# A change to a kernel

A Trainium2 kernel in Tile for eight cores. Each change is traced through the code before it is run; then its result is given, and at the end why.

## The inputs

From the reference program:

~~~python
kernel_name = 'mk_seq_postln_d1_jaxref_r4_cfb98f'
_drawn_inputs = setup_float32
def setup_float32(seed: int=0):
    np.random.seed(seed)
    _w = jnp.asarray
    def _L0_attn_setup():
        import jax, jax.numpy as jnp
        import numpy as np
        B, T, C = (8, 512, 256)
        key = jax.random.key(0)
        ks = jax.random.split(key, 5)
        s_in = 1.0 / np.sqrt(C)
        s3 = 1.0 / np.sqrt(3 * C)
        return {'x': jax.random.normal(ks[0], (B, T, C), dtype=jnp.float32), 'w_attn': jax.random.normal(ks[1], (C, 3 * C), dtype=jnp.float32) * s_in, 'b_attn': jnp.zeros((3 * C,), dtype=jnp.float32), 'w_proj': jax.random.normal(ks[2], (C, C), dtype=jnp.float32) * s_in, 'b_proj': jnp.zeros((C,), dtype=jnp.float32)}
    _L0_attn_in = _L0_attn_setup()
    def _L0_ffn_setup():
        import jax, jax.numpy as jnp
        import numpy as np
        CAPACITY_RATIO = 0.75
        key = jax.random.key(0)
        k1, k2, k3 = jax.random.split(key, 3)
        B, L, D = (4, 2048, 256)
        x = jax.random.normal(k1, (B, L, D), dtype=jnp.float32)
        w_router = jax.random.normal(k2, (D,), dtype=jnp.float32) * 0.02
        w_block = jax.random.normal(k3, (D, D), dtype=jnp.float32) * 0.02
        return {'x': x, 'w_router': w_router, 'w_block': w_block}
    _L0_ffn_in = _L0_ffn_setup()
    _d = {'L0_attn_x': _L0_attn_in['x'], 'L0_attn_w_attn': _L0_attn_in['w_attn'], 'L0_attn_b_attn': _L0_attn_in['b_attn'], 'L0_attn_w_proj': _L0_attn_in['w_proj'], 'L0_attn_b_proj': _L0_attn_in['b_proj'], 'L0_ffn_w_router': _L0_ffn_in['w_router'], 'L0_ffn_w_block': _L0_ffn_in['w_block']}
    _x0 = _d['L0_attn_x']
    _d['L0_attn_x'] = jax.random.normal(jax.random.fold_in(jax.random.key(0), 1), (2, 4096, 256), dtype=_x0.dtype)
    del _x0
    return _d
def setup_float32(seed=0):
    import zlib
    import numpy as np
    out = dict(_drawn_inputs(seed))
    spreads = {'L0_attn_b_attn': (0.0, 0.1), 'L0_attn_b_proj': (0.0, 0.1)}
    factors = {}
    for name, (base, spread) in spreads.items():
        noise = np.random.default_rng([zlib.crc32(name.encode()), seed]).standard_normal(out[name].shape)
        drawn = base * np.exp(spread * noise) if base else spread * noise
        out[name] = jnp.asarray(drawn.astype(out[name].dtype))
    for name, factor in factors.items():
        out[name] = (out[name] * factor).astype(out[name].dtype)
    return out
def setup_inputs():
    return {k: jnp.asarray(v).astype(jnp.bfloat16) for k, v in setup_float32(0).items()}
~~~

## The kernel

This version passes the check below.

~~~python
from concourse import mybir, bass
import concourse.tile as tile
from concourse.libnrt import PhysicalAddress, logical_to_physical_core_id
from concourse.kernels.custom_comms.operand import get_peer_info
F32 = mybir.dt.float32
BF = mybir.dt.bfloat16
I32 = mybir.dt.int32
A = mybir.AluOpType
AF = mybir.ActivationFunctionType
ET = mybir.EngineType
AX = mybir.AxisListType
GROUPS = [list(range(8))]
KSEL = 3072
NOUT = 4096 - KSEL
NT = (2, 4, 4)
EPS = 1e-5
VW = 260
GC = 0.044715
GK = 0.7978845608028654
SAFE = 55.0
def input_shard_spec():
    return {}
def _phys(arm, r):
    p = logical_to_physical_core_id(arm.logical - arm.logical % 8 + r, arm.node_id_4, trn_type="TRN2")
    return PhysicalAddress.from_phys(p, node_id=arm.node_id_4) if isinstance(p, int) else p
def kernel(tc, ins, outs):
    nc = tc.nc
    x = ins["L0_attn_x"]
    out = outs[0]
    w_attn, b_attn = ins["L0_attn_w_attn"], ins["L0_attn_b_attn"]
    w_proj, b_proj = ins["L0_attn_w_proj"], ins["L0_attn_b_proj"]
    w_r, w_b = ins["L0_ffn_w_router"], ins["L0_ffn_w_block"]
    V, S, G, T = nc.vector, nc.scalar, nc.gpsimd, nc.tensor
    with tc.sbuf_pool(name="const", bufs=1) as cp, \
            tc.sbuf_pool(name="pp", bufs=4) as pp, tc.sbuf_pool(name="cmp", bufs=12) as cmp_, tc.sbuf_pool(name="cmq", bufs=6) as cmq, \
            tc.sbuf_pool(name="wk", bufs=2) as wk, tc.sbuf_pool(name="w1", bufs=1) as w1, \
            tc.psum_pool(name="psS", bufs=3) as psS, \
            tc.psum_pool(name="psC", bufs=1) as psC, \
            tc.psum_pool(name="psA", bufs=2) as psA, \
            tc.psum_pool(name="psM", bufs=1) as psM, \
            tc.manual_schedule():
        pid = nc.sync.partition_id()
        wqk_in = cp.tile([128, 2, 512], BF, name="wqk_in")
        wv_in = cp.tile([128, 2, 256], BF, name="wv_in")
        wp = cp.tile([128, 2, 256], BF, name="wp")
        wblk = cp.tile([128, 2, 256], BF, name="wblk")
        bq = cp.tile([128, 2], BF, name="bq")
        bv = cp.tile([128, 2], BF, name="bv")
        bp = cp.tile([1, 256], BF, name="bp")
        wr = cp.tile([1, 256], BF, name="wr")
        xc = [cp.tile([128, 4, 256], BF, name=f"xc{b}") for b in range(2)]
        xo = [cp.tile([128, 4, 256], BF, name=f"xo{b}") for b in range(2)]
        wa3 = w_attn.rearrange("(h p) n -> p h n", p=128)
        xc_view = [x[b].rearrange("(g r p) c -> r p g c", g=4, r=8, p=128) for b in range(2)]
        xo_view = [x[b].rearrange("(g p r) c -> r p g c", g=4, p=128, r=8) for b in range(2)]
        def ld(t, view):
            nc.sync.dma_start(out=t[:], in_=view[bass.ds(pid, 1)].rearrange("r p g c -> p (r g) c"))
        S.dma_start(out=wqk_in[:], in_=wa3[:, :, 0:512])
        ld(xc[0], xc_view[0])
        ld(xo[0], xo_view[0])
        S.dma_start(out=wv_in[:], in_=wa3[:, :, 512:768])
        nc.sync.dma_start(out=wp[:], in_=w_proj.rearrange("(h p) n -> p h n", p=128))
        ld(xc[1], xc_view[1])
        S.dma_start(out=bq[:], in_=b_attn[0:256].rearrange("(h p) -> p h", p=128))
        S.dma_start(out=bv[:], in_=b_attn[512:768].rearrange("(h p) -> p h", p=128))
        ld(xo[1], xo_view[1])
        S.dma_start(out=bp[:], in_=b_proj.rearrange("(o n) -> o n", o=1))
        nc.sync.dma_start(out=wr[:], in_=w_r.rearrange("(o n) -> o n", o=1))
        nc.sync.dma_start(out=wblk[:], in_=w_b.rearrange("(h p) n -> p h n", p=128))
        onesb = cp.tile([128, 128], BF, name="onesb")
        V.memset(onesb[:], 1.0)
        ident = cp.tile([128, 128], BF, name="ident")
        G.affine_select(ident[:], onesb[:], [[-1, 128]], A.is_equal, 0.0, base=0, channel_multiplier=1)
        ones32 = cp.tile([128, 128], F32, name="ones32")
        V.memset(ones32[:], 1.0)
        halfb = cp.tile([128, 1], BF, name="halfb")
        V.memset(halfb[:], 0.5)
        pidv = V.partition_id()
        rtab = cp.tile([128, 8], F32, name="rtab")
        G.iota(rtab[:], [[1, 8]], base=0, channel_multiplier=0, allow_small_or_imprecise_dtypes=True)
        rcol = cp.tile([128, 1], F32, name="rcol")
        V.tensor_copy(rcol[:], rtab[:, bass.ds(pidv, 1)])
        ident32 = cp.tile([128, 128], F32, name="ident32")
        G.affine_select(ident32[:], ones32[:], [[-1, 128]], A.is_equal, 0.0, base=0, channel_multiplier=1)
        mhalf = cp.tile([128, 2], F32, name="mhalf")
        V.memset(mhalf[:], -0.5)
        PB = [cp.tile([128, 4, 128], BF, name=f"PB{i}") for i in range(2)]
        mio = w1.tile([128, 4, 64], F32, name="big2")
        G.iota(mio[:], [[-128, 4], [8, 64]], base=0, channel_multiplier=-1, allow_small_or_imprecise_dtypes=True)
        riota = cp.tile([128, 128], F32, name="riota")
        G.iota(riota[:], [[1, 128]], base=0, channel_multiplier=-8, allow_small_or_imprecise_dtypes=True)
        kio = {}
        for n in (2, 4):
            kio[n] = cp.tile([128, n], F32, name=f"kio{n}")
            G.iota(kio[n][:], [[1, n]], base=1, channel_multiplier=n, allow_small_or_imprecise_dtypes=True)
        phalf = cp.tile([128, 1], F32, name="phalf")
        G.memset(phalf[:], 0.5)
        lim = {}
        for n in (2, 4):
            lim[n] = cp.tile([128, n], F32, name=f"lim{n}")
            G.memset(lim[n][:, 0:n // 2], NOUT + 0.75)
            G.memset(lim[n][:, n // 2:n], 2.0 * (NOUT + 0.75) - 4096.0)
        gtab = cp.tile([128, 4], F32, name="gtab")
        G.iota(gtab[:], [[1024, 4]], base=0, channel_multiplier=0, allow_small_or_imprecise_dtypes=True)
        for t in PB:
            G.memset(t[:], 0.0)
        XT = [cp.tile([128, 4, 8, 256], BF, name=f"XT{b}") for b in range(2)]
        VX = [cp.tile([128, 4, 8, VW], BF, name=f"VX{b}") for b in range(2)]
        nmall = [cp.tile([128, 8, 1], F32, name=f"nmall{b}") for b in range(2)]
        vo = [cp.tile([128, 4, VW], BF, name=f"vo{b}") for b in range(2)]
        xcT = [cp.tile([128, 4, 2, 128], BF, name=f"xcT{b}") for b in range(2)]
        xoT = [cp.tile([128, 2, 512], BF, name=f"xoT{b}") for b in range(2)]
        GT = [cp.tile([128, 2, 512], BF, name=f"GT{b}") for b in range(2)]
        xn2 = cp.tile([128, 2, 4], F32, name="xn2")
        nm = cp.tile([128, 2], F32, name="nm")
        def xT(b, g, j, h):
            return XT[b][:, g, j, h * 128:(h + 1) * 128]
        slots = {"m": psM, "u": psM, "s": psS, "av": psA}
        def pt_(tag, shape, dt):
            return slots[tag].tile(shape, dt, name=tag)
        def evac(eng, o, i):
            V.tensor_copy(o, i) if eng == "v" else S.copy(o, i)
        def transp_c(b, gp, tag, eng):
            ps = pt_(tag, [128, 2, 2, 128], BF)
            for k in range(2):
                for h in range(2):
                    T.transpose(ps[:, k, h, :], xc[b][:, 2 * gp + k, h * 128:(h + 1) * 128], ident[:])
            evac(eng, xcT[b][:, 2 * gp:2 * gp + 2], ps[:])
        def transp_o(b, h, tag, eng):
            ps = pt_(tag, [128, 512], BF)
            for g in range(4):
                T.transpose(ps[:, g * 128:(g + 1) * 128], xo[b][:, g, h * 128:(h + 1) * 128], ident[:])
            evac(eng, xoT[b][:, h, :], ps[:])
        def make_G(b, ch, tag, eng):
            ps = pt_(tag, [128, 512], F32)
            for h in range(2):
                T.matmul(ps[:], wqk[:, h, ch * 128:(ch + 1) * 128], xoT[b][:, h, :], start=h == 0, stop=h == 1)
            if eng == "v":
                V.tensor_scalar(GT[b][:, ch, :], ps[:], gb[:, ch:ch + 1], None, A.add)
            else:
                S.activation(GT[b][:, ch, :], ps[:], AF.Identity, bias=gb[:, ch:ch + 1])
        def make_V(b, g, tag, eng):
            ps = pt_(tag, [128, 256], F32)
            for h in range(2):
                T.matmul(ps[:], xcT[b][:, g, h, :], wvp[:, h, :], start=h == 0, stop=False)
            T.matmul(ps[:], onesb[0:1, :], bias1[:], start=False, stop=True)
            evac(eng, vo[b][:, g, 0:256], ps[:])
        def norms(b, engs):
            for g in range(4):
                if engs[g] == "v":
                    junk = wk.tile([128, 256], BF, name="junk")
                    V.scalar_tensor_tensor(junk[:], xc[b][:, g, :], 1.0, xc[b][:, g, :], A.mult, A.mult, accum_out=xn2[:, b, g:g + 1])
                else:
                    junk = wk.tile([128, 256], F32, name="sq")
                    S.activation(junk[:], xc[b][:, g, :], AF.Square, accum_out=xn2[:, b, g:g + 1])
            V.tensor_reduce(nm[:, b:b + 1], xn2[:, b, :], axis=AX.X, op=A.max)
        def bcast(cc, k, dst, src, local=None):
            inc = cc.remote_dma_broadcast_einops(dst, src, remote_sem=cc.sems[k], local_sem=local, repeat="R p f -> S p R f")
            return (k, inc, dst)
        def send_xT(cc, k, b, g, local=None):
            return bcast(cc, k, XT[b][:, g], xcT[b][:, g, :, :].rearrange("p h n -> p (h n)"), local)
        def send_V(cc, k, b, g, local=None):
            return bcast(cc, k, VX[b][:, g], vo[b][:, g, :], local)
        def transpose_w(src, col0, tag, eng, name):
            t = pp.tile([128, 2, 256], BF, name="P")
            ps = pt_(tag, [128, 2, 256], BF)
            for dh in range(2):
                for ch in range(2):
                    T.transpose(ps[:, dh, ch * 128:(ch + 1) * 128], src[:, ch, col0 + dh * 128: col0 + dh * 128 + 128], ident[:])
            evac(eng, t[:], ps[:])
            return t
        def wprod(o, lT, r_, ch, tag, eng):
            ps = pt_(tag, [128, 256], F32)
            for dh in range(2):
                T.matmul(ps[:], lT[:, dh, ch * 128:(ch + 1) * 128], r_[:, dh, :], start=dh == 0, stop=dh == 1)
            evac(eng, o[:, ch, :], ps[:])
        ALL = [XT[0][:], VX[0][:], nmall[0][:], nmall[1][:]]
        mask = cp.tile([128, 4, 64], BF, name="mask")
        with tc.collective(replica_groups=GROUPS, shared_outs=ALL, sems=10) as cc:
            warm = psM.tile([128, 512], F32, name="m")
            for _ in range(26):
                T.matmul(warm[:, 0:128], onesb[:], onesb[:], start=True, stop=True)
            V.memset(vo[0][:, :, 256:VW], 1.0)
            V.memset(vo[1][:, :, 256:VW], 1.0)
            V.tensor_scalar(mask[:], mio[:], rcol[:, 0:1], 0.0, A.add, A.is_lt)
            V.tensor_scalar(mask[:], mask[:], -30000.0, None, A.mult)
            norms(0, "vvss")
            wqT = transpose_w(wqk_in, 0, "m", "v", "wqT")
            wkT = transpose_w(wqk_in, 256, "u", "s", "wkT")
            transp_c(0, 0, "av", "v")
            transp_c(0, 1, "av", "s")
            incs = [bcast(cc, 8, nmall[0][:], nm[:, 0:1])]
            incs.append(send_xT(cc, 0, 0, 0))
            incs.append(send_xT(cc, 1, 0, 1))
            wqk = cp.tile([128, 2, 256], BF, name="wqk")
            wprod(wqk, wqT, wkT, 0, "m", "v")
            wprod(wqk, wqT, wkT, 1, "u", "s")
            wvT = transpose_w(wv_in, 0, "s", "v", "wvT")
            gb = cp.tile([128, 2], F32, name="gb")
            ps = psS.tile([128, 2], F32, name="s")
            for ch in range(2):
                for dh in range(2):
                    T.matmul(ps[:, ch:ch + 1], wkT[:, dh, ch * 128:(ch + 1) * 128], bq[:, dh:dh + 1], start=dh == 0, stop=dh == 1)
            V.tensor_copy(gb[:], ps[:])
            transp_o(0, 0, "av", "v")
            transp_o(0, 1, "av", "s")
            ps = psM.tile([1, 256], F32, name="u")
            for dh in range(2):
                T.matmul(ps[:], bv[:, dh:dh + 1], wp[:, dh, :], start=dh == 0, stop=dh == 1)
            bias1 = cp.tile([1, 256], BF, name="bias1")
            V.tensor_tensor(bias1[:], ps[:], bp[:], A.add)
            wvp = cp.tile([128, 2, 256], BF, name="wvp")
            wprod(wvp, wvT, wp, 0, "m", "v")
            wprod(wvp, wvT, wp, 1, "u", "s")
            make_G(0, 0, "s", "v")
            make_G(0, 1, "s", "s")
            make_V(0, 0, "av", "v")
            make_V(0, 1, "av", "s")
            incs.append(send_V(cc, 4, 0, 0))
            incs.append(send_V(cc, 5, 0, 1))
            cat = [cp.tile([128, 2], F32, name=f"cat{b}") for b in range(2)]
            flags = [cp.tile([1, 1], I32, name=f"flag{b}") for b in range(2)]
            def g_norm(b):
                gsq = w1.tile([128, 2, 512], BF, name="big2")
                V.tensor_tensor(gsq[:], GT[b][:], GT[b][:], A.mult)
                yield
                ps = psM.tile([128, 4], F32, name="m")
                for g in range(4):
                    for h in range(2):
                        T.matmul(ps[:, g:g + 1], gsq[:, h, g * 128:(g + 1) * 128], onesb[:, 0:1], start=h == 0, stop=h == 1)
                V.tensor_reduce(cat[b][:, 0:1], ps[:], axis=AX.X, op=A.max)
                yield
            def x_norm(b):
                V.tensor_reduce(cat[b][:, 1:2], nmall[b][:, :, 0], axis=AX.X, op=A.max)
                yield
                ps = psM.tile([1, 2, 128], F32, name="m")
                for k in range(2):
                    T.matmul(ps[:, k, :], cat[b][:, k:k + 1], ident32[:], start=True, stop=True)
                xm = wk.tile([1, 2], F32, name="xm")
                V.tensor_reduce(xm[:], ps[:], axis=AX.X, op=A.max)
                V.tensor_scalar(flags[b][:], xm[:, 0:1], xm[:, 1:2], (SAFE * 16.0) ** 2, A.mult, A.is_gt)
                yield
            cc.wait_inc(cc.sems[8], incs[0][1], acquire=[nmall[0][:]])
            for _ in g_norm(0):
                pass
            for _ in x_norm(0):
                pass
            make_V(0, 2, "av", "s")
            make_V(0, 3, "av", "s")
            incs.append(send_xT(cc, 2, 0, 2))
            incs.append(send_V(cc, 6, 0, 2))
            incs.append(send_xT(cc, 3, 0, 3))
            incs.append(send_V(cc, 7, 0, 3))
            norms(1, "vvss")
            incs.append(bcast(cc, 9, nmall[1][:], nm[:, 1:2]))
            for k, inc, dst in incs[1:]:
                cc.wait_inc(cc.sems[k], inc, acquire=[dst])
        wrB = cp.tile([128, 256], F32, name="wrB")
        lo = cp.tile([128, 1], F32, name="lo")
        stp = cp.tile([128, len(NT)], F32, name="stp")
        def rows():
            wsum = cp.tile([1, 1], F32, name="wsum")
            wrc = cp.tile([1, 256], F32, name="wrc")
            V.tensor_reduce(wsum[:], wr[:], axis=AX.X, op=A.add)
            V.tensor_scalar(wsum[:], wsum[:], 1.0 / 256.0, None, A.mult)
            V.tensor_scalar(wrc[:], wr[:], wsum[:, 0:1], None, A.subtract)
            yield
            ps = psM.tile([128, 256], F32, name="m")
            T.matmul(ps[:], ones32[0:1, :], wrc[:], start=True, stop=True)
            S.copy(wrB[:], ps[:])
            yield
            junk = wk.tile([128, 256], BF, name="junk")
            wn = cp.tile([128, 1], F32, name="wn")
            V.scalar_tensor_tensor(junk[:], wrB[:], 1.0, wrB[:], A.mult, A.mult, accum_out=wn[:])
            G.tensor_tensor(wn[:], wn[:], phalf[:], A.pow)
            G.tensor_scalar(lo[:], wn[:], -16.05, None, A.mult)
            f = 2.0 * 16.05
            for k, n in enumerate(NT):
                f /= 128.0 * n
                G.tensor_scalar(stp[:, k:k + 1], wn[:], f, None, A.mult)
            yield
        def slow(b):
            ri3 = w1.tile([128, 8, 128], F32, name="big1")
            for R in range(8):
                V.tensor_scalar(ri3[:, R, :], riota[:], 128.0 * R, None, A.add)
            with tc.For_i(0, 4) as g:
                mo = wk.tile([128, 1], F32, name="mo")
                acc = w1.tile([128, 257], F32, name="acc")
                V.memset(mo[:], -1e30)
                V.memset(acc[:], 0.0)
                with tc.For_i(0, 4) as gp:
                    thr = wk.tile([128, 1], F32, name="thr")
                    V.tensor_tensor(thr[:], gtab[:, bass.ds(g, 1)], gtab[:, bass.ds(gp, 1)], A.subtract)
                    V.tensor_tensor(thr[:], thr[:], rcol[:], A.add)
                    am = w1.tile([128, 8, 128], F32, name="big2")
                    V.tensor_scalar(am[:], ri3[:], thr[:, 0:1], -1e30, A.is_gt, A.mult)
                    for hf in range(2):
                        ps = psS.tile([128, 4, 128], F32, name="s")
                        for h in range(2):
                            T.matmul(ps[:], GT[b][:, h, bass.ds(g * 128, 128)],
                                     XT[b][:, bass.ds(gp, 1), 4 * hf:4 * hf + 4, h * 128:(h + 1) * 128].rearrange("p o r n -> p (o r) n"),
                                     start=h == 0, stop=h == 1)
                        V.tensor_tensor(am[:, 4 * hf:4 * hf + 4, :], ps[:], am[:, 4 * hf:4 * hf + 4, :], A.add)
                    mn = wk.tile([128, 1], F32, name="mn")
                    V.tensor_reduce(mn[:], am[:], axis=AX.XY, op=A.max)
                    V.tensor_tensor(mn[:], mn[:], mo[:], A.max)
                    nmx = wk.tile([128, 1], F32, name="nmx")
                    V.tensor_scalar(nmx[:], mn[:], -1.0 / 16.0, None, A.mult)
                    al = wk.tile([128, 1], F32, name="al")
                    S.activation(al[:], mo[:], AF.Exp, bias=nmx[:, 0:1], scale=1.0 / 16.0)
                    V.tensor_copy(mo[:], mn[:])
                    Pr = w1.tile([128, 8, 128], BF, name="Pr")
                    S.activation(Pr[:], am[:], AF.Exp, bias=nmx[:, 0:1], scale=1.0 / 16.0)
                    pt = psM.tile([128, 8, 128], BF, name="m")
                    for R in range(8):
                        T.transpose(pt[:, R, :], Pr[:, R, :], ident[:])
                    Pk = w1.tile([128, 8, 128], BF, name="Pk")
                    V.tensor_copy(Pk[:], pt[:])
                    av = psA.tile([128, 512], F32, name="av")
                    for R in range(8):
                        T.matmul(av[:, 0:257], Pk[:, R, :], VX[b][:, bass.ds(gp, 1), R, 0:257].rearrange("p o n -> p (o n)"),
                                 start=R == 0, stop=R == 7, skip_group_check=True)
                    V.scalar_tensor_tensor(acc[:], acc[:], al[:, 0:1], av[:, 0:257], A.mult, A.add)
                rs_ = wk.tile([128, 1], F32, name="rDs")
                V.reciprocal(rs_[:], acc[:, 256:257])
                xbg = xo[b][:, bass.ds(g, 1), :].rearrange("p o n -> p (o n)")
                V.scalar_tensor_tensor(xbg, acc[:, 0:256], rs_[:, 0:1], xbg, A.mult, A.add)
            V.memset(GT[b][:], 0.0)
            V.memset(VX[b][:].rearrange("p g r n -> p (g r) n")[:, :, 0:256], 0.0)
        def guard(b):
            fv = nc.values_load(flags[b][0:1, 0:1], min_val=0, max_val=1)
            with tc.If(fv > 0):
                slow(b)
        def prep1():
            def alt():
                return "m" if ulock[0] else "u"
            yield from rows()
            transp_c(1, 0, "m", "v")
            transp_c(1, 1, alt(), "s")
            yield
            transp_o(1, 0, "m", "v")
            transp_o(1, 1, alt(), "s")
            yield
            make_V(1, 0, "m", "v")
            make_V(1, 1, alt(), "s")
            yield
            make_V(1, 2, "m", "v")
            make_V(1, 3, alt(), "s")
            yield
            make_G(1, 0, "m", "v")
            make_G(1, 1, alt(), "s")
            yield
            with tc.collective(replica_groups=GROUPS, shared_outs=[XT[1][:], VX[1][:]], sems=10) as cc:
                loc = cc.sems[9]
                inc = []
                for g in range(4):
                    inc += [send_xT(cc, g, 1, g, loc), send_V(cc, 4 + g, 1, g, loc)]
                for k, n_, dst in inc:
                    cc.wait_inc(cc.sems[k], n_, acquire=[dst])
            sent1.append((cc, loc, len(inc)))
            yield from g_norm(1)
            yield from x_norm(1)
        sent1 = []
        ulock = [False]
        rb = [[cp.tile([128, 8, 256], BF, name=f"rb{b}{g}") for g in range(4)] for b in range(2)]
        hh = [[cp.tile([128, 256], F32, name=f"hh{b}{g}") for g in range(4)] for b in range(2)]
        yu = [[cp.tile([128, 256], F32, name=f"yu{b}{g}") for g in range(4)] for b in range(2)]
        dz = hh
        row = [cp.tile([128, 512], F32, name=f"row{b}") for b in range(2)]
        SETS = [(0, 2), (2, 3), (3, 4)]
        sc0 = cp.tile([128, 4], F32, name="sc0")
        sc1 = [cp.tile([128, z - a], F32, name=f"sc1{k}") for k, (a, z) in enumerate(SETS)]
        sx = [cp.tile([128, 8, z - a], F32, name=f"sx{k}") for k, (a, z) in enumerate(SETS)]
        sel = [cp.tile([128, 4], F32, name=f"sel{b}") for b in range(2)]
        ffn_done = [0, 0]
        npb = [0]
        pcn = psC.tile([128, 4], F32, name="c")
        ncount = [0]
        r2s = [cp.tile([128, 4], F32, name=f"r2s{b}") for b in range(2)]
        rowd = [0, 0]
        def emit_S(grp):
            b, g, kind, gp, j0 = grp
            ps = psS.tile([128, 4, 128], F32, name="s")
            q0 = g * 128
            if kind == "B":
                P = PB[npb[0] % 2]
                npb[0] += 1
                for j in range(4):
                    for h in range(2):
                        T.matmul(ps[:, j, 0:64], xT(b, gp, j0 + j, h), GT[b][:, h, q0 + 64:q0 + 128], start=h == 0 and j == 0, stop=False, skip_group_check=True)
                T.matmul(ps[:, :, 0:64], ident[:], mask[:], start=False, stop=True, skip_group_check=True)
                S.activation(P[:, :, 64:128], ps[:, :, 0:64], AF.Exp, scale=1.0 / 16.0)
                return P
            P = pp.tile([128, 4, 128], BF, name="P")
            for j in range(4):
                for h in range(2):
                    T.matmul(ps[:, j, :], xT(b, gp, j0 + j, h), GT[b][:, h, q0:q0 + 128], start=h == 0 and j == 0, stop=kind == "F" and j == 3 and h == 1, skip_group_check=True)
            if kind == "A":
                T.matmul(ps[:, :, 0:64], ident[:], mask[:], start=False, stop=True, skip_group_check=True)
            S.activation(P[:], ps[:], AF.Exp, scale=1.0 / 16.0)
            return P
        avt = {}
        def emit_AV(grp, P, first, last):
            b, g, kind, gp, j0 = grp
            if first:
                avt[b, g] = psA.tile([128, 512], F32, name="av")
            for j in range(4):
                T.matmul(avt[b, g][:, 0:257], P[:, j, :], VX[b][:, gp, j0 + j, 0:257], start=first and j == 0, stop=last and j == 3, skip_group_check=True)
        gens = []
        def post(b, g):
            av = avt[b, g]
            e = [k for k, (a, z) in enumerate(SETS) if a <= g < z][0]
            scg = sc1[e][:, g - SETS[e][0]:g - SETS[e][0] + 1] if b else sc0[:, g:g + 1]
            rD = wk.tile([128, 1], F32, name="rD")
            V.reciprocal(rD[:], av[:, 256:257])
            h_ = hh[b][g]
            V.scalar_tensor_tensor(h_[:], av[:, 0:256], rD[:, 0:1], xo[b][:, g, :], A.mult, A.add)
            bs = wk.tile([128, 6], F32, name="bs")
            mv = wk.tile([128, 2], F32, name="mv")
            V.bn_stats(bs[:], h_[:])
            junk = wk.tile([128, 256], BF, name="junk")
            dot = wk.tile([128, 1], F32, name="dot")
            V.scalar_tensor_tensor(junk[:], h_[:], 1.0, wrB[:], A.mult, A.mult, accum_out=dot[:])
            V.bn_aggr(mv[:], bs[:])
            vv = wk.tile([128, 2], F32, name="vv")
            V.tensor_scalar(vv[:, 0:1], mv[:, 1:2], EPS, None, A.add)
            V.tensor_scalar(vv[:, 1:2], mv[:, 1:2], (4.0 + EPS) / 4.0, EPS * EPS / 4.0, A.mult, A.add)
            rp = wk.tile([128, 2], F32, name="rp")
            nb = wk.tile([128, 2], F32, name="nb")
            G.tensor_tensor(rp[:], vv[:], mhalf[:], A.pow)
            G.tensor_tensor(scg, dot[:], rp[:, 0:1], A.mult)
            if b and g == SETS[e][1] - 1:
                gens.append(exch(e))
            elif not b and g == 3:
                gens.append(search())
            G.tensor_scalar(nb[:], rp[:], mv[:, 0:1], -1.0, A.mult, A.mult)
            r2 = r2s[b][:, g:g + 1]
            G.tensor_scalar(r2, rp[:, 0:1], 2.0, None, A.mult)
            yield
            yield
            yield
            x1b = wk.tile([128, 256], BF, name="x1b")
            S.activation(x1b[:], h_[:], AF.Identity, bias=nb[:, 0:1], scale=rp[:, 0:1])
            G.tensor_scalar(yu[b][g][:], h_[:], rp[:, 1:2], nb[:, 1:2], A.mult, A.add)
            yield
            yield
            pr = psM.tile([128, 128], F32, name="m")
            T.matmul(pr[:], scg.to_broadcast([128, 128]), ident32[:], start=True, stop=True)
            S.copy(row[b][:, g * 128:(g + 1) * 128], pr[:])
            rowd[b] += 1
            yield
            pt = psM.tile([128, 2, 128], BF, name="m")
            for h in range(2):
                T.transpose(pt[:, h, :], x1b[:, h * 128:(h + 1) * 128], ident[:])
            x1T = wk.tile([128, 2, 128], BF, name="x1T")
            V.tensor_copy(x1T[:], pt[:])
            yield
            yield
            while ulock[0]:
                yield
            ulock[0] = True
            u = psM.tile([128, 256], F32, name="u")
            for h in range(2):
                T.matmul(u[:], x1T[:, h, :], wblk[:, h, :], start=h == 0, stop=h == 1)
            sq = wk.tile([128, 256], F32, name="sq")
            S.activation(sq[:], u[:], AF.Square)
            yield
            V.scalar_tensor_tensor(sq[:], sq[:], 1.0 / GC, u[:], A.add, A.mult)
            yield
            th = sq
            S.activation(th[:], sq[:], AF.Tanh, scale=GK * GC)
            yield
            V.scalar_tensor_tensor(th[:], th[:], 1.0, u[:], A.add, A.mult)
            ulock[0] = False
            z = wk.tile([128, 256], F32, name="z")
            V.scalar_tensor_tensor(z[:], h_[:], r2, th[:], A.mult, A.add)
            bs2 = wk.tile([128, 6], F32, name="bs2")
            mv2 = wk.tile([128, 2], F32, name="mv2")
            V.bn_stats(bs2[:], z[:])
            V.bn_aggr(mv2[:], bs2[:])
            rz = wk.tile([128, 1], F32, name="rz")
            nz = wk.tile([128, 1], F32, name="nz")
            G.tensor_scalar(rz[:], mv2[:, 1:2], 4.0 * EPS, None, A.add)
            G.tensor_tensor(rz[:], rz[:], mhalf[:, 0:1], A.pow)
            G.tensor_scalar(nz[:], rz[:], mv2[:, 0:1], -1.0, A.mult, A.mult)
            yield
            yield
            yield
            ys = z
            S.activation(ys[:], z[:], AF.Identity, bias=nz[:, 0:1], scale=rz[:, 0:1])
            G.tensor_tensor(dz[b][g][:], ys[:], yu[b][g][:], A.subtract)
            ffn_done[b] += 1
        def drain1():
            if sent1:
                c1, loc, n = sent1.pop()
                c1.wait_inc(loc, n * nc.gpsimd.remote_dma_broadcast_local_sem_inc, acquire_for_writing=[xcT[1][:], vo[1][:]], block_collective=True)
        def search():
            while rowd[0] < 4:
                yield
            drain1()
            for k, n in enumerate(NT):
                st = stp[:, k:k + 1]
                thr = wk.tile([128, 4], F32, name="thr4")
                V.tensor_scalar(thr[:, 0:n], kio[n][:], st, lo[:, 0:1], A.mult, A.add)
                cl = wk.tile([128, 4], F32, name="cl")
                for c in range(n):
                    if c < n // 2:
                        cm = cmp_.tile([128, 512], BF, name="cmv")
                        V.tensor_scalar(cm[:], row[0][:], thr[:, c:c + 1], 0.0, A.is_lt, A.add, accum_out=cl[:, c:c + 1])
                    else:
                        cm = cmq.tile([128, 512], BF, name="cms")
                        S.activation(cm[:], row[0][:], AF.Sign, bias=thr[:, c:c + 1], scale=-1.0, accum_out=cl[:, c:c + 1])
                    if c % 2 == n // 2 - 1:
                        yield
                ca = cp.tile([128, 8, n], F32, name=f"ca{k}")
                with tc.collective(replica_groups=GROUPS, shared_outs=[ca[:]], sems=1) as cc:
                    inc = cc.remote_dma_broadcast_einops(ca[:], cl[:, 0:n], remote_sem=cc.sems[0], repeat="R p f -> S p R f")
                    cc.wait_inc(cc.sems[0], inc, acquire=[ca[:]])
                yield
                yield
                yield
                tot = wk.tile([128, 4], F32, name="tot")
                V.tensor_reduce(tot[:, 0:n], ca[:].rearrange("p r n -> p n r"), axis=AX.X, op=A.add)
                ok = wk.tile([128, 4], BF, name="ok")
                V.tensor_tensor(ok[:, 0:n], tot[:, 0:n], lim[n][:], A.is_lt)
                yield
                ps = psM.tile([128, 1], F32, name="m")
                for c in range(n):
                    T.matmul(ps[:], onesb[:], ok[:, c:c + 1], start=c == 0, stop=c == n - 1)
                V.scalar_tensor_tensor(lo[:], ps[:], st, lo[:], A.mult, A.add)
            V.tensor_scalar(sel[0][:], sc0[:], lo[:, 0:1], None, A.is_ge)
            while ffn_done[0] < 4:
                yield
            with tc.collective(replica_groups=GROUPS, shared_outs=[t[:] for t in rb[0]], sems=4, stream="send0") as cc:
                deliver(cc, cc.sems, 0)
            search_done[0] = True
        def deliver(cc, sems, b):
            ov = out[b].rearrange("(g p r) c -> g p r c", g=4, p=128)
            for g in range(4):
                V.scalar_tensor_tensor(rb[b][g][:, 0, :], dz[b][g][:], sel[b][:, g:g + 1], yu[b][g][:], A.mult, A.add)
            for arm in tc.SwitchCoreId([ET.Pool, ET.SP]):
                me = arm.logical % 8
                root = _phys(arm, 0)
                if me:
                    p = get_peer_info(arm.pa, root)
                    for g in range(4):
                        cc.remote_dma(rb[b][g][:, me], rb[b][g][:, 0], remote_sem=sems[g], pid=p.peer_pid,
                                      routing_id=p.peer_routing_id, dma_engine_mask=p.peer_dma_mask)
                else:
                    n = sum(bin(get_peer_info(_phys(arm, r), root).peer_dma_mask).count("1") for r in range(1, 8))
                    cc.wait_entry_barrier(synchronizes=[t[:] for t in rb[b]])
                    for g in range(4):
                        cc.wait_inc(sems[g], n, acquire=[rb[b][g][:]])
                        nc.sync.dma_start(out=ov[g], in_=rb[b][g][:])
        nhalf = [0.0] * 4
        def count(cms):
            for cm, w, lo_, hi_, k in cms:
                for i in range(k):
                    for n in range(lo_, hi_):
                        o = (i * (hi_ - lo_) + n - lo_) * 128
                        T.matmul(pcn[:, n:n + 1], cm[:, o:o + 128], w[:, 0:1], start=ncount[0] == 0, stop=True, skip_group_check=True)
                        ncount[0] += 1
        def cmp_cols(eng, e, c, k, lo_, hi_):
            sxe = sx[e][:].rearrange("p r n -> p (r n)")
            cm = (cmq if eng == "s" else cmp_).tile([128, 512], BF, name="cms" if eng == "s" else "cmv")
            w = (hi_ - lo_) * 128
            src = row[1][:, lo_ * 128:hi_ * 128]
            if eng == "s":
                S.activation(cm[:, 0:w], src, AF.Sign, bias=sxe[:, c:c + 1], scale=-1.0)
                for n in range(lo_, hi_):
                    nhalf[n] += 64.0
            elif k == 1:
                V.tensor_scalar(cm[:, 0:w], src, sxe[:, c:c + 1], None, A.is_lt)
            else:
                V.tensor_tensor(cm[:, 0:k * w].rearrange("p (k n) -> p k n", k=k), src[:, None, :].broadcast_to([128, k, w]),
                                sxe[:, c:c + k][:, :, None].broadcast_to([128, k, w]), A.is_lt)
            return (cm, halfb if eng == "s" else onesb, lo_, hi_, k)
        def compare(e, lo_, hi_, per, lag):
            pend = [None] * lag
            left = 8 * (SETS[e][1] - SETS[e][0])
            c = 0
            while c < left or any(pend):
                nxt = []
                done = pend.pop(0)
                if done:
                    count(done)
                for eng in per:
                    k = min(4 if eng == "t" else 1, left - c)
                    if k:
                        nxt.append(cmp_cols(eng, e, c, k, lo_, hi_))
                        c += k
                pend.append(nxt)
                yield
        set_done = [False] * 3
        def exch(e):
            drain1()
            last = e == 2
            if last:
                while not search_done[0]:
                    yield
            if not last:
                with tc.collective(replica_groups=GROUPS, shared_outs=[sx[e][:]], sems=1) as cc:
                    swap(cc, e)
                yield
                yield
                yield from ranks(e)
                return
            with tc.collective(replica_groups=GROUPS, shared_outs=[sx[e][:]] + [t[:] for t in rb[1]], sems=5, stream="send1") as cc:
                swap(cc, e)
                yield
                yield
                yield from ranks(e)
                while ffn_done[1] < 4:
                    yield
                for n in range(4):
                    V.tensor_scalar(sel[1][:, n:n + 1], pcn[:, n:n + 1], KSEL - 0.25 - nhalf[n], None, A.is_lt)
                deliver(cc, cc.sems[1:], 1)
        def swap(cc, e):
            inc = cc.remote_dma_broadcast_einops(sx[e][:], sc1[e][:], remote_sem=cc.sems[0], repeat="R p f -> S p R f")
            cc.wait_inc(cc.sems[0], inc, acquire=[sx[e][:]])
        def ranks(e):
            a, z = SETS[e]
            last = e == 2
            while rowd[1] < z:
                yield
            for p in range(e):
                while not set_done[p]:
                    yield
                yield from compare(p, a, z, ["t", "s", "s"], 3)
            if not last:
                yield
            yield from compare(e, 0, z, ["v"] * 5 + ["s"] * 3 if last else ["v", "v", "s"], 1 if last else 3)
            set_done[e] = True
        search_done = [False]
        def advance():
            for gen in list(gens):
                try:
                    next(gen)
                except StopIteration:
                    gens.remove(gen)
        groups = []
        for b in range(2):
            for g in range(4):
                groups += [(b, g, "A", g, 0), (b, g, "B", g, 4)] + [(b, g, "F", gp, j0) for gp in range(g) for j0 in (0, 4)]
        pend = []
        def run_AV():
            pg, pP, first, last = pend.pop(0)
            emit_AV(pg, pP, first, last)
            if last:
                gens.append(post(pg[0], pg[1]))
            advance()
        gens.append(prep1())
        for k, grp in enumerate(groups):
            if k == 0:
                guard(0)
            elif k == 19:
                guard(1)
            if len(pend) == 2:
                run_AV()
            P = emit_S(grp)
            pend.append((grp, P, k == 0 or groups[k - 1][:2] != grp[:2], k + 1 == len(groups) or groups[k + 1][:2] != grp[:2]))
        while pend:
            run_AV()
        while gens:
            advance()
~~~

## The check

Each version is built for the chip and then run in the instruction-level simulator with its race detector on. The run must end, and the outputs must be finite and agree with the reference within bounds. A version can fail by a data race, a semaphore race, a deadlock, NaN or inf, wrong values, a read of memory that it has not written, or a refusal by the build. The simulator fills memory that was never written with NaN and refuses most reads of bytes that still belong to an earlier tile. Tile gives a tile its slot at its first write; tiles of one tag take their slots in the order in which the code first writes them, while other ready work may be reordered; a deadlock over slots is found when the kernel is built. The race detector takes semaphore waits and drains, with what follows from them, as order. Queue order serves between TensorE's matmuls and transposes, except in the row-tile case below; on another engine it does not order a compute instruction's write after an earlier compute instruction's read, whatever the distance. It also counts as data races, when nothing orders them, two engines on one PSUM bank and 32-partition quadrant, reads included; two matmuls from different row tiles of one tiling mode into one bank and quadrant; and two Pool instructions in which different Q7 cores both read or both write the same 16 partitions, the cores being counted from each operand's start partition. A wait on an engine's compute instruction covers its earlier compute instructions. Most reads of SBUF or PSUM bytes last written under another tensor's name are refused, padding included.

## Change 1, to the kernel above

~~~diff
--- before.py
+++ after.py
@@ -439,15 +439,14 @@
             yield
             yield
             yield
+            pr = psM.tile([128, 128], F32, name="m")
+            T.matmul(pr[:], scg.to_broadcast([128, 128]), ident32[:], start=True, stop=True)
             x1b = wk.tile([128, 256], BF, name="x1b")
             S.activation(x1b[:], h_[:], AF.Identity, bias=nb[:, 0:1], scale=rp[:, 0:1])
-            G.tensor_scalar(yu[b][g][:], h_[:], rp[:, 1:2], nb[:, 1:2], A.mult, A.add)
-            yield
-            yield
-            pr = psM.tile([128, 128], F32, name="m")
-            T.matmul(pr[:], scg.to_broadcast([128, 128]), ident32[:], start=True, stop=True)
             S.copy(row[b][:, g * 128:(g + 1) * 128], pr[:])
             rowd[b] += 1
+            G.tensor_scalar(yu[b][g][:], h_[:], rp[:, 1:2], nb[:, 1:2], A.mult, A.add)
+            yield
             yield
             pt = psM.tile([128, 2, 128], BF, name="m")
             for h in range(2):
@@ -497,7 +496,6 @@
         def search():
             while rowd[0] < 4:
                 yield
-            drain1()
             for k, n in enumerate(NT):
                 st = stp[:, k:k + 1]
                 thr = wk.tile([128, 4], F32, name="thr4")
@@ -510,12 +508,9 @@
                     else:
                         cm = cmq.tile([128, 512], BF, name="cms")
                         S.activation(cm[:], row[0][:], AF.Sign, bias=thr[:, c:c + 1], scale=-1.0, accum_out=cl[:, c:c + 1])
-                    if c % 2 == n // 2 - 1:
-                        yield
-                ca = cp.tile([128, 8, n], F32, name=f"ca{k}")
-                with tc.collective(replica_groups=GROUPS, shared_outs=[ca[:]], sems=1) as cc:
-                    inc = cc.remote_dma_broadcast_einops(ca[:], cl[:, 0:n], remote_sem=cc.sems[0], repeat="R p f -> S p R f")
-                    cc.wait_inc(cc.sems[0], inc, acquire=[ca[:]])
+                yield
+                ca = cas[k]
+                swap(k, ca[:], cl[:, 0:n])
                 yield
                 yield
                 yield
@@ -531,10 +526,11 @@
             V.tensor_scalar(sel[0][:], sc0[:], lo[:, 0:1], None, A.is_ge)
             while ffn_done[0] < 4:
                 yield
-            with tc.collective(replica_groups=GROUPS, shared_outs=[t[:] for t in rb[0]], sems=4, stream="send0") as cc:
-                deliver(cc, cc.sems, 0)
-            search_done[0] = True
-        def deliver(cc, sems, b):
+            while not swapped[0]:
+                yield
+            deliver(0)
+        def deliver(b):
+            cc, sems = late[0], late[0].sems[6 + 4 * b:10 + 4 * b]
             ov = out[b].rearrange("(g p r) c -> g p r c", g=4, p=128)
             for g in range(4):
                 V.scalar_tensor_tensor(rb[b][g][:, 0, :], dz[b][g][:], sel[b][:, g:g + 1], yu[b][g][:], A.mult, A.add)
@@ -593,31 +589,21 @@
                 yield
         set_done = [False] * 3
         def exch(e):
-            drain1()
-            last = e == 2
-            if last:
-                while not search_done[0]:
-                    yield
-            if not last:
-                with tc.collective(replica_groups=GROUPS, shared_outs=[sx[e][:]], sems=1) as cc:
-                    swap(cc, e)
-                yield
-                yield
-                yield from ranks(e)
-                return
-            with tc.collective(replica_groups=GROUPS, shared_outs=[sx[e][:]] + [t[:] for t in rb[1]], sems=5, stream="send1") as cc:
-                swap(cc, e)
-                yield
-                yield
-                yield from ranks(e)
+            swap(3 + e, sx[e][:], sc1[e][:])
+            swapped[0] = e == 2
+            yield
+            yield
+            yield from ranks(e)
+            if e == 2:
                 while ffn_done[1] < 4:
                     yield
                 for n in range(4):
                     V.tensor_scalar(sel[1][:, n:n + 1], pcn[:, n:n + 1], KSEL - 0.25 - nhalf[n], None, A.is_lt)
-                deliver(cc, cc.sems[1:], 1)
-        def swap(cc, e):
-            inc = cc.remote_dma_broadcast_einops(sx[e][:], sc1[e][:], remote_sem=cc.sems[0], repeat="R p f -> S p R f")
-            cc.wait_inc(cc.sems[0], inc, acquire=[sx[e][:]])
+                deliver(1)
+        def swap(k, dst, src):
+            cc = late[0]
+            inc = cc.remote_dma_broadcast_einops(dst, src, remote_sem=cc.sems[k], repeat="R p f -> S p R f")
+            cc.wait_inc(cc.sems[k], inc, acquire=[dst])
         def ranks(e):
             a, z = SETS[e]
             last = e == 2
@@ -631,13 +617,16 @@
                 yield
             yield from compare(e, 0, z, ["v"] * 5 + ["s"] * 3 if last else ["v", "v", "s"], 1 if last else 3)
             set_done[e] = True
-        search_done = [False]
+        swapped = [False]
+        late = [None]
+        cas = [cp.tile([128, 8, n], F32, name=f"ca{k}") for k, n in enumerate(NT)]
         def advance():
             for gen in list(gens):
                 try:
                     next(gen)
                 except StopIteration:
                     gens.remove(gen)
+        KG = 19
         groups = []
         for b in range(2):
             for g in range(4):
@@ -647,19 +636,26 @@
             pg, pP, first, last = pend.pop(0)
             emit_AV(pg, pP, first, last)
             if last:
-                gens.append(post(pg[0], pg[1]))
+                gens.insert(0, post(pg[0], pg[1]))
             advance()
         gens.append(prep1())
-        for k, grp in enumerate(groups):
-            if k == 0:
-                guard(0)
-            elif k == 19:
-                guard(1)
+        def step(k):
+            grp = groups[k]
             if len(pend) == 2:
                 run_AV()
             P = emit_S(grp)
             pend.append((grp, P, k == 0 or groups[k - 1][:2] != grp[:2], k + 1 == len(groups) or groups[k + 1][:2] != grp[:2]))
-        while pend:
-            run_AV()
-        while gens:
-            advance()
+        guard(0)
+        for k in range(KG):
+            step(k)
+        guard(1)
+        drain1()
+        outs_late = [t[:] for t in cas + sx + rb[0] + rb[1]]
+        with tc.collective(replica_groups=GROUPS, shared_outs=outs_late, sems=14) as cc:
+            late[0] = cc
+            for k in range(KG, len(groups)):
+                step(k)
+            while pend:
+                run_AV()
+            while gens:
+                advance()
~~~

### Trace

1. Hunks in order.
- `post`: the `pr` matmul (psM tag "m") and `S.copy` into `row[b]` move two yields earlier; the Pool write of `yu` follows them. One yield fewer.
- `search`: `drain1()` goes; one yield per round; `ca` comes from `cas[k]`; the exchange goes through `swap(k, ...)`.
- `search` tail and `deliver`: no own collective; it waits for `swapped[0]`; semaphores are `late[0].sems[6 + 4 * b:10 + 4 * b]`.
- `exch`/`swap`: semaphores 3 to 5 of the late collective; `search_done` goes.
- Globals: `swapped`, `late`, `cas` (tiles of 8·n floats per partition), `KG = 19`.
- `run_AV`: `gens.insert(0, post(...))` in place of `gens.append`.
- Main loop: `step(k)`; `guard(1)`, `drain1()`, then one collective with 14 semaphores around the rest.

2. `post`, the moved `pr`. Is `scg` written before `T.matmul(pr[:], scg.to_broadcast(...), ident32[:])`? `G.tensor_tensor(scg, dot[:], rp[:, 0:1], A.mult)` is in the first segment of the same generator, three yields earlier. Tag "m" has one slot; `pr` is written and then read by `S.copy` before the next yield, so no other "m" tile comes between. `x1b` between them uses only SBUF. Closed.

3. Timetable of the groups. For b=0 the group counts are 2, 4, 6, 8, so the last groups are k = 1, 5, 11, 19; for b=1 they are 21, 25, 31, 39. `step(k)` runs the AV of group k-2. The post of (0,3) thus starts in step 21, and `search` after it, so `late[0]` is set before its first use. Closed.

4. `drain1()` after `guard(1)`: has `prep1` sent by then? Advances happen in steps 2 to 18, 17 in all. `prep1` yields 3 times in `rows` and 5 times after, and meets its collective in the 9th advance; `x_norm(1)` ends in the 12th. `sent1` is therefore filled, `flags[1]` is written before `guard(1)`, and no collective nests in the late one. Closed.

5. Semaphore indices: search 0 to 2, exch 3 to 5, deliver(0) 6 to 9, deliver(1) 10 to 13. These are 14 distinct ones, `sems=14`. Each sees one round. Closed. `wait_entry_barrier` is now called twice in one collective on the root; its inside is not printed, and nothing is claimed about it.

6. `cl` comes from `wk` with 2 slots, so round 2 rewrites round 0's source of a broadcast. Is that send finished? Round 2's `thr` depends on `lo`, that on `tot`, that on `cas[1]` after its `wait_inc`. Each peer issues its round 1 broadcast only after its own wait for round 0, so the arrival of all of round 1 follows the arrival of round 0 everywhere. By causality the source has been read. Closed.

7. `swapped[0] = e == 2`: exch 0 and 1 leave False, exch 2 sets True, and it is started last, by post (1,3). `search` then proceeds. No circular wait: exch(2) no longer waits for the search. `ranks` waits for `set_done[p]` of earlier sets only. Closed.

8. `ulock` under the reversed order. With post (0,3) starting at advance t=0, it takes `u` at 7 and releases at 10. Post (1,0), started at 2, tries at 9 and 10, runs before the older one, and takes the lock at 11. Post (1,1), started at 6, first tries at 13 and takes it at 15, after the release at 14. `x1T` has two slots: (1,1) writes its tile at 11, when (0,3) had its last read at 7. No third live tile. Closed.

9. `gens.insert(0, post(pg[0], pg[1]))` also puts a post ahead of `prep1`. Does any post read what `prep1` writes? The first segment of `post` contains `V.scalar_tensor_tensor(junk[:], h_[:], 1.0, wrB[:], A.mult, A.mult, accum_out=dot[:])`. The only write of `wrB` is `S.copy(wrB[:], ps[:])` in `rows()`, between the first and the second yield, reached through `yield from rows()` at the head of `prep1`.

10. By hand. `gens` is `[prep1]` before the loop.
- Steps 0 and 1: `pend` has fewer than two entries, so no `run_AV`.
- Step 2: `run_AV` pops group 0, `last` is False since group 1 is also (0,0). `advance()` runs `prep1` once: `wsum`, `wrc`, then the first yield. `wrB` is not written.
- Step 3: `run_AV` pops group 1, `last` is True since group 2 is (0,1). `gens` becomes `[post(0,0), prep1]`. `advance()` goes through `list(gens)` in order: post(0,0) first, which emits `reciprocal`, `h_`, `bn_stats` and then the read of `wrB[:]`. Only afterwards does `prep1` take its second step, with the matmul and `S.copy(wrB[:], ps[:])`.

With the former `append`, the list was `[prep1, post(0,0)]`, and the copy was emitted just ahead of the read in that same advance. The margin was zero advances, and the reversal uses it up.

11. Can something else save it? `tc.manual_schedule()` is on, and dependences follow the order of the code: a read before the first write gets no wait on the later write, but makes the later write wait on the read. `wrB = cp.tile(...)` is a fresh tile with no memset, no DMA and no write in `slow` or in the first collective. Its name is not shared. So the VectorE instruction has no producer for `wrB`: at that point the tile does not even have a first write.

12. Others that `prep1` feeds: `lo` and `stp` are written in its third advance and read by `search` much later; xT, VX and GT of batch 1 are read from `guard(1)` on. These close. Later posts, from (0,1) at the run of group 5, find `wrB` written. Only post(0,0) is hit.

13. Weighing. The late collective, its semaphores and the freed order of deliveries hold as far as the printed lines go. The certain fault is the read of `wrB` by post(0,0) one generator too early, on every core and every schedule. It is met either when the build looks for the tile's writer or when the simulator reads the unwritten bytes; the NaN in `dot` and `scg` would only be the consequence. The forecast is a refused read of memory that was never written.

Verdict before the run: it reads memory that it has not written, or goes out of bounds (chance of passing: 3 in 100).

### Result

The version read memory that it had not written, or went out of bounds.

~~~text
concourse.bass_interp.WorkerFailure: Worker process crashed during simulation: 2 (exit code 1), 3 (exit code 1), 4 (exit code 1), 5 (exit code 1), 6 (exit code 1), 7 (exit code 1)
Worker 2 raised RuntimeError: Attempt to read data for sbuf tensor wrB_407 (id: 74) accessed memory that's uninitialized
(The other workers' errors are in this exception's `raised`, and on stderr.)
~~~

## Trying a fix

Step 10 of the trace already found this fault. The refused read of sbuf tensor `wrB_407` (id 74), raised by worker 2, is the `wrB[:]` operand in post(0,0), emitted before `prep1` writes it. Only this post needs to stand behind `prep1`; every later one can keep `insert(0, ...)`.

~~~diff
--- before.py
+++ after.py
@@ -637,5 +637,5 @@
             emit_AV(pg, pP, first, last)
             if last:
-                gens.insert(0, post(pg[0], pg[1]))
+                gens.insert(1 if pg[:2] == (0, 0) else 0, post(pg[0], pg[1]))
             advance()
         gens.append(prep1())
~~~

At step 3 the list becomes `[prep1, post(0,0)]`, so `S.copy(wrB[:], ps[:])` is emitted before the read and VectorE waits for it. Later posts start after that write. The schedule of `prep1` and the order of later posts stay; `cms` peaks at five live tiles of six while search overlaps a ranking. The remaining risk is what the refusal hid: two `wait_entry_barrier` calls and deliveries inside one collective with 14 semaphores. Chance of passing: 66 in 100.

The patched version passed the check.

The pass confirms that the refused read is gone and that no second fault shows in the check; the patched version was not run on a chip. The patch cures the fault: `wrB` now has its producer ahead of post(0,0), and no check is quieted. It gives up only that post's place at the front; later posts keep theirs. The `cms` count in the forecast agrees with the printed lines, but no run tested it alone.

## Why change 1 failed

The rule is how Tile tracks accesses: emission order makes the dependence, and a read emitted before the first write has no producer to wait for. In the kernel before the change, `gens.append(post(pg[0], pg[1]))` left `prep1` first in the list, and that alone protected the read. A chip run (not run) would be harmed: stale bytes in `wrB` would enter `dot`, `sc0`, `row[0]` and the selection.

The trace in hindsight. Steps 9 to 11 decided it, and they hold.

Recounted: before `guard(1)` AV runs in steps 2 to 18, 17 advances; batches of 2, 4, 6 and 8 groups; `flags[1]` in the 12th advance; `u` taken at 7 and released at 10; 14 semaphores, 3 + 3 + 4 + 4. All agree.

Step 5 left the inside of `wait_entry_barrier` open. The patched version still has the root call it twice in one collective, still drops the search's `drain1()`, and still puts every post but post(0,0) at the front. Its pass settles those doubts for the check only. Step 13 left open whether build or simulator meets the read; the message shows the simulator. No second fault was named.

To carry over. When the order in which generators are resumed changes, list for each generator what it reads from another, and count by hand the advance in which the producer emits its first write against the first read, above all where both fall in one pass.
